# A change to a kernel

A Trainium2 kernel in raw Bass. Each change is traced through the code before it is run; then its result is given, and at the end why.

## The inputs

From the reference program:

~~~python
kernel_name = 'mk_hybrid_d1_jaxref_r8_fc9cd8'
~~~

The reference program's inputs, by name, type and shape:

~~~text
L0_attn_a_x: float32 [1, 1024, 256]
L0_attn_a_wq: float32 [2048, 256]
L0_attn_a_wk: float32 [512, 256]
L0_attn_a_wv: float32 [512, 256]
L0_attn_a_wo: float32 [256, 2048]
L0_attn_b_in_proj_w: float32 [1156, 256]
L0_attn_b_conv_w: float32 [640, 4]
L0_attn_b_conv_b: float32 [640]
L0_attn_b_dt_bias: float32 [4]
L0_attn_b_A_log: float32 [4]
L0_attn_b_D: float32 [4]
L0_attn_b_norm_w: float32 [512]
L0_attn_b_out_proj_w: float32 [256, 512]
L0_ffn_gate_w: float32 [8, 256]
L0_ffn_w_up: float32 [704, 256]
L0_ffn_w_gate: float32 [704, 256]
L0_ffn_w_down: float32 [256, 704]
L0_ffn_up_A: float32 [8, 16, 256]
L0_ffn_up_B: float32 [8, 704, 16]
L0_ffn_gate_A: float32 [8, 16, 256]
L0_ffn_gate_B: float32 [8, 704, 16]
L0_ffn_down_A: float32 [8, 16, 704]
L0_ffn_down_B: float32 [8, 256, 16]
~~~

## The kernel

This version passes the check below. Parts that the changes do not touch are left out, as marked.

~~~python
from contextlib import ExitStack
import numpy as np
import concourse.bass as bass
from concourse import mybir
F32 = mybir.dt.float32
F32R = mybir.dt.float32r
BF16 = mybir.dt.bfloat16
U16 = mybir.dt.uint16
U32 = mybir.dt.uint32
ALU = mybir.AluOpType
ACT = mybir.ActivationFunctionType
AX = mybir.AxisListType
P = 128
T = 1024
NT = T // P
D = 256
KB = D // P
# ... lines 18 to 47 left out
INNER, NH, STATE, CONV = 512, 4, 64, 4
CB = 6
INP_COLS = INNER + INNER + 2 * P
C_ID, C_AFTER, C_UPTO, C_ONES = (P * i for i in range(4))
# ... lines 52 to 55 left out
PR_CS = PR_GW + KB * EXPERTS
CS_LO, CS_RA, CS_RB, CS_LA, CS_LB = (PR_CS + n for n in (0, 1, 5, 9, 17))
PR_END = PR_CS + 25
# ... lines 59 to 63 left out
FB_DA = FB_DN + D
FB = FB_DA + ER
F_DB = F_BLK + HB * FB
F_END = F_DB + D
F_CUTS = [0] + [F_BLK + b * FB for b in range(HB + 1)] + [F_END]
M_IN, M_OUT = 0, KB * INP_COLS
M_END = M_OUT + NH * D
M_CUTS = [0, 2 * KB * P, 6 * KB * P, M_OUT, M_END]
def build(nc, ins, out, phases=4):
    ctx = ExitStack()
    with ctx:
# ... lines 75 to 82 left out
        def at(name, shape, dt, offset):
            return nc.alloc_sbuf_tensor_at(name, shape, dt, offset=offset)
# ... lines 85 to 89 left out
        par = keep("params", [P, PR_END], F32)
        x = keep("x_resid", [P, NT, D], F32)
# ... lines 92 to 104 left out
        A_W = A_PR + -(-(3 * NB_Q * KBLK * 4) // 32) * 32 + 1056
        A_Q = A_W + 32768
        A_O = A_Q + 16384
# ... lines 108 to 114 left out
        ones = cf[:, C_ONES:C_ONES + P]
        PS = ctx.enter_context(nc.psum_tensor("psum", [P, 8, 512], F32))
        def bank(i):
            return PS[:, i, :]
        xT = at("xT_hl", [P, 2, KB, T], F32R, A_X)
        xn_in_xT = at("xn", [P, 2, KB, T], F32, A_X)
        def f32(ap):
            return ap.bitcast(F32)
# ... lines 123 to 137 left out
        def layer_norm(x_ready, xt_free, banks, banks_free):
            turn = ln_turns.pop(0)
            def xn(t):
                h, i = divmod(t, HT)
                return xn_in_xT[:, i // KB, i % KB, HALF * h:HALF * h + D]
# ... lines 143 to 151 left out
            def veps_dve(e, h):
                need(e, "aggr", HT * (h + 1))
                e.tensor_scalar(veps[:, HT * h:HT * h + HT], mv[:, HT * h:HT * h + HT, 1], LN_EPS, None,
                                ALU.add).then_inc(LN["veps"], 1)
# ... lines 156 to 160 left out
            def norm_dve(e, h):
                xt_free(e, h)
                need(e, "rstd", h + 1)
                for t in range(HT * h, HT * h + HT):
                    e.tensor_scalar(xn(t), x[:, t, :], mv[:, t, 0:1], rstd[:, t:t + 1],
                                    ALU.subtract, ALU.mult).then_inc(LN["xn"], 1)
# ... lines 167 to 195 left out
        def attention():
# ... lines 197 to 201 left out
            qT = at("qT", [P, T, GROUP], F32, A_Q)
# ... lines 203 to 206 left out
            wo_hl = at("wo_hl", [P, 2, 2, GROUP, D], F32R, A_WO)
# ... lines 208 to 269 left out
            def sync(e):
                for n, name in enumerate(loads):
# ... lines 272 to 277 left out
                    if n == 3:
                        e.dma_start(cb_bits[:, :], ins["cb"]).then_inc(s_cb, 16)
                        e.dma_start(par[:, :], ins["par"]).then_inc(s_par, 16)
# ... lines 281 to 299 left out
            def pe(e):
# ... lines 301 to 386 left out
                def project(n):
# ... lines 388 to 392 left out
                    for h in range(GROUP):
                        m = three(e, bank(7)[:, 0:D], lambda w: oT_hl[:, w, h, t * P:(t + 1) * P],
# ... lines 395 to 415 left out
            def act(e):
# ... lines 417 to 433 left out
                def exps(u):
# ... lines 435 to 438 left out
                    for n in range(parts):
                        m = e.activation(p[:, n, :], p[:, n, :], ACT.Exp, bias=NEGM[0:rows, u % 4, n:n + 1],
# ... lines 441 to 454 left out
                e.activation(gw_hl[:, 0:GW_PARTS // 2], par[:, PR_GW:PR_CS], ACT.Copy).then_inc(s_gwh, 1)
# ... lines 456 to 482 left out
            def dve(e):
# ... lines 484 to 507 left out
                def row_max(u):
# ... lines 509 to 518 left out
                    e.tensor_tensor(masked, bank(u % 2)[0:rows, 0:n].rearrange("p (n k) -> p n k", n=parts),
                                    (cb[0:rows, B_M0:B_M1] if j == 0 else cb[0:rows, B_M1:B_END])
                                    .rearrange("p (n k) -> p n k", n=parts), ALU.add).then_inc(s_mask, 1)
# ... lines 522 to 524 left out
                    e.tensor_reduce(NEGM[0:rows, u % 4, 0:parts], masked, AX.X, ALU.max, negate=True).then_inc(s_max, 1)
# ... lines 526 to 534 left out
                e.tensor_tensor(gw_hl[:, GW_PARTS // 2:GW_PARTS], par[:, PR_GW:PR_CS], f32(gw_hl[:, 0:GW_PARTS // 2]),
# ... lines 536 to 546 left out
                def add(n):
# ... lines 548 to 550 left out
                    e.tensor_tensor(x[:, n % NT, :], bank(7)[:, 0:D], x[:, n % NT, :], ALU.add).then_inc(s_add, 1)
                for i in range(STEPS):
# ... lines 553 to 558 left out
                    if i in y_tile:
                        add(y_tile[i])
# ... lines 561 to 568 left out
            def pool(e):
# ... lines 570 to 578 left out
                def normalise(u):
# ... lines 580 to 582 left out
                    if units[u][1] == 0:
                        e.tensor_tensor(p, p, spread(r, P), ALU.mult).then_inc(s_nrm, 1)
# ... lines 585 to 589 left out
                    e.tensor_tensor(wide, p[:, :, SINK:KBLK], spread(r, KB_WIN), ALU.mult)
                    e.tensor_tensor(z[:, :, 0:SINK], p[:, :, 0:SINK], spread(r, SINK), ALU.mult).then_inc(s_nrm, 1)
# ... lines 592 to 629 left out
        assert A_V + 2 * F_END * 4 <= A_W and A_W + F_END * 4 <= A_Q
        F_EVENTS = dict(lg=2, lgt=2, lgr=2, lgc=2, m8=NT, ix=NT, ixf=2, hot=4, mt=1, mtT=1, gm=1, dg=1, nm=1, nmc=1, ex=SLOTS, sum=1,
                        rs=1, wt=1, wb=4, wbc=4, u=4, uhi=4, ulo=4, mk=4, mk0=2, mk1=4, um_dve=4, um_pool=12,
                        da=2, dd0=4, dd=2, dh=2, dl=2, y=2, add=4)
        F_EVENTS |= {n: 2 * HB for n in "a b d sil0 sil1 t0 t1 ch0 ch1 mix mxh mxl".split()} | dict(chh=4 * HB, chl=4 * HB)
        FS = {n: sem(f"ffn_{n}") for n in F_EVENTS}
        def ffn(tag, first, before):
            um_hl = at(f"{tag}_um", [P, 2, SLOTS, 2, 2, HALF], F32R, A_Q)
            wb = at(f"{tag}_wb", [P, SLOTS, T], F32, A_Q + 32768)
            mT = at(f"{tag}_mT", [P, 3, T], BF16, A_Q + 40960)
            hot = at(f"{tag}_hot", [P, SLOTS, NT, P], BF16, A_Q + 47104)
            U_CH = A_Q + 51200
# ... lines 642 to 712 left out
            def top(e, h):
# ... lines 714 to 723 left out
                if h:
                    e.tensor_reduce(MT, m8[:, :, 0:2].rearrange("p t k -> p k t"), AX.X, ALU.max).then_inc(FS["mt"], 1)
# ... lines 726 to 770 left out
            def pe(e):
# ... lines 772 to 791 left out
                e.matmul(bank(7)[:, P:P + 2], ones[0:2, :], DG, start=True, stop=True).then_inc(FS["nm"], 1)
                lora_a(e, 1, (1,))
                need(e, "ex", SLOTS)
                e.matmul(bank(7)[:, P + 2:P + 4], ones, SUM, start=True, stop=True).then_inc(FS["sum"], 1)
# ... lines 796 to 809 left out
                def down(i):
# ... lines 811 to 819 left out
                    if b == HB - 1:
                        m.then_inc(FS["da"], 1)
                    if h == 1 and b == 0:
                        need(e, "add", 2)
                    need(e, "mxl", i + 1)
                    for t in range(HT):
                        m = three(e, bank(4 + t // 2)[:, (t % 2) * D:(t % 2 + 1) * D],
                                  lambda w: mix_hl[:, i % 2, w, t * P:(t + 1) * P],
                                  lambda w: blk(w, b, FB_DN, D),
                                  b == 0 and t % 2 == 0, False, skip_group_check=True)
                    m.then_inc(FS["d"], 1)
                def lora_down(h):
                    weights(e, [NPIECE - 1])
                    need(e, "dl", h + 1)
                    for t in range(HT):
                        m = three(e, bank(4 + t // 2)[:, (t % 2) * D:(t % 2 + 1) * D],
                                  lambda w: d_hl[:, w, t * P:(t + 1) * P], lambda w: w_hl[:, w, F_DB:F_DB + D],
# ... lines 837 to 854 left out
            def act(e):
# ... lines 856 to 878 left out
                for s in range(SLOTS):
                    e.activation(EX[:, s, :], m8[:, :, s], ACT.Exp, bias=NM[:, s:s + 1],
                                 accum_out=SUM[:, s:s + 1]).then_inc(FS["ex"], 1)
                def silu(i, s):
                    need(e, "ab"[s], i + 1)
                    if i >= 1:
                        need(e, f"t{s}", i)
                    e.activation(sil[:, s, :], bank(i % 2), ACT.Silu).then_inc(FS[f"sil{s}"], 1)
# ... lines 887 to 890 left out
                for h in range(2):
                    silu(0, h)
# ... lines 893 to 908 left out
                for i in range(N + 1):
                    if i == HB + 2:
                        lora_hi(0)
                    if 1 <= i < N:
                        silu(i, 0)
                    if i >= 2:
                        silu(i - 1, 1)
# ... lines 916 to 925 left out
            def dve(e):
# ... lines 927 to 936 left out
                def a_lo(h):
                    for which in range(2):
                        need(e, "uhi", 2 * h + which + 1)
                        e.scalar_tensor_tensor(out=us_hl[:, h, which, LO, :], in0=bank(4 + which), scalar=ALPHA,
                                               in1=f32(us_hl[:, h, which, HI, :]), op0=ALU.mult,
# ... lines 942 to 947 left out
                def gated(i, s):
# ... lines 949 to 951 left out
                    e.tensor_tensor(tt[:, s, :], bank(2 + i % 2), sil[:, s, :], ALU.mult).then_inc(FS[f"t{s}"], 1)
# ... lines 953 to 962 left out
                for which in range(2):
                    for w in (HI, LO):
                        e.tensor_tensor(um_hl[:, 0, 0, which, w, :], f32(us_hl[:, 0, which, w, :]),
                                        mT[:, 0, half(0)], ALU.mult).then_inc(FS["um_dve"], 1)
                top(e, 1)
                need(e, "mtT", 1)
                e.tensor_reduce(GM, bank(7)[0:2, 0:P], AX.X, ALU.max, negate=True).then_inc(FS["gm"], 1)
                need(e, "gm", 1)
                e.tensor_scalar(DG, ident[0:2, 0:2], GM, None, ALU.mult).then_inc(FS["dg"], 1)
# ... lines 972 to 978 left out
                e.tensor_tensor(WT, EX, spread(RS, NT), ALU.mult).then_inc(FS["wt"], 1)
# ... lines 980 to 983 left out
                def slot(i, s):
# ... lines 985 to 993 left out
                    e.tensor_tensor(ch[:, i % 2, s, :], tt[:, s, :], wb[:, s, half(h)], ALU.mult).then_inc(FS[f"ch{s}"], 1)
# ... lines 995 to 1002 left out
                def lora_mask(h):
                    need(e, "da", h + 1)
# ... lines 1005 to 1007 left out
                    for s in range(SLOTS):
                        e.scalar_tensor_tensor(out=dd[:, s, :], in0=bank(6 + s), scalar=ALPHA, in1=mT[:, s, half(h)],
                                               op0=ALU.mult, op1=ALU.mult).then_inc(FS["dd0"], 1)
                    need(e, "dd0", 2 * (h + 1))
                    e.tensor_tensor(dd[:, 2, :], dd[:, 0, :], dd[:, 1, :], ALU.add).then_inc(FS["dd"], 1)
                    need(e, "dh", h + 1)
                    e.tensor_tensor(d_hl[:, LO, :], dd[:, 2, :], f32(d_hl[:, HI, :]), ALU.subtract).then_inc(FS["dl"], 1)
                def add(h):
                    need(e, "y", h + 1)
                    for b in range(2):
                        t = HT * h + 2 * b
                        e.tensor_tensor(x[:, t:t + 2, :], bank(4 + b).rearrange("p (t n) -> p t n", t=2),
                                        x[:, t:t + 2, :], ALU.add).then_inc(FS["add"], 1)
                for i in range(N + 1):
# ... lines 1022 to 1025 left out
                    if i == HB + 2:
                        add(0)
# ... lines 1028 to 1043 left out
                add(1)
            def pool(e):
# ... lines 1046 to 1049 left out
                def masked(h, s):
                    for which in range(2):
                        for w in (HI, LO):
                            e.tensor_tensor(um_hl[:, h, s, which, w, :], f32(us_hl[:, h, which, w, :]),
                                            mT[:, (0, 2)[s], half(h)], ALU.mult).then_inc(FS["um_pool"], 1)
# ... lines 1055 to 1062 left out
                for i in range(N):
# ... lines 1064 to 1073 left out
                    e.tensor_tensor(mix[:, i % 2, :], ch[:, i % 2, 0, :], ch[:, i % 2, 1, :], ALU.add).then_inc(FS["mix"], 1)
# ... lines 1075 to 1079 left out
            phase.update(sync=sync, pe=pe, act=act, dve=dve, pool=pool, split0=split0,
# ... lines 1081 to 1083 left out
                         x_ready=lambda e, t: need(e, "add", t // 2 + 1),
                         xt_free=lambda e, h: need(e, "a", HB * (h + 1)),
                         free=lambda e: need(e, "add", 4),
                         banks_free=lambda e: need(e, "t1", N - 1),
                         um0_done=lambda e: need(e, "b", HB), um1_done=lambda e: need(e, "b", N),
                         tt_done=lambda e: need(e, "ch1", N), base_done=lambda e: need(e, "t1", N))
            return phase
        def mixer(before):
            GAP = A_V + 2 * F_END * 4
            m_raw = at("ssd_w_raw", [P, M_END], F32, A_Q)
            W0 = 2 * KB * P
            assert M_CUTS[1] == W0 and M_CUTS[2] - M_CUTS[1] == M_CUTS[3] - M_CUTS[2] == 2 * W0
            w0 = [at(f"ssd_w0_{n}", [P, W0], F32R, o)[:, :] for n, o in (("hi", A_Q + 14336), ("lo", A_Q + 73728))]
            wz_hl = at("ssd_w_z_hl", [P, 2, 2 * W0], F32R, A_Q + 16384)
            wc_hl = at("ssd_w_conv_hl", [P, 2, 2 * W0], F32R, A_Q + 24576)
            w_out = [at(f"ssd_w_out_{n}", [P, NH * D], F32R, o)[:, :] for n, o in (("hi", GAP), ("lo", A_Q + 75776))]
            assert 4 * M_END <= 14336
            sd = at("ssd_small", [P, 13 * 32], F32, GAP + 4096)
            assert GAP + 4096 + 13 * 128 <= A_W
            zs = at("silu_z", [P, NH, T], F32, A_W + 8192)
            dt_in = at("dt_in", [P, T], F32, A_W + 24576)
            cb_pre = at("conv_cb", [P, T], F32, A_W + 28672)
            xs = at("xs", [P, NH, T], F32, A_Q + 32768)
            xsD = at("xs_D", [P, NH, T], F32, A_Q + 49152)
            bcT = at("bcT", [P, 2, T], F32, A_Q + 65536)
            halo = small[:, 0:CB * (CONV - 1)].rearrange("p (b k) -> p b k", b=CB)
            parts = small[:, 64:64 + CB * (CONV - 1)].rearrange("p (b k) -> p b k", b=CB)
            carry = small[:, 32:32 + CB * (CONV - 1)].rearrange("p (b k) -> p b k", b=CB)
            V, AV, E1, U1, L1, D1, Z1, N1, R1, SP, DT, DA, RL = (sd[:, 32 * i:32 * i + 32] for i in range(13))
            AN, VE, RI = sm[:, 0:4], sm[:, 8:16], sm[:, 16:24]
            slots = ([A_Q + 2048 * i for i in range(7)] + [A_Q + 16384 + 2048 * i for i in range(8)]
                     + [A_W + 2048 * i for i in range(4)] + [A_W + 24576, A_W + 26624, A_W + 28672])
            def pair(name, dt=F32):
                return [at(f"{name}{n}", [P, NH, P], dt, slots.pop(0))[:, :, :] for n in range(2)]
            slots = slots[2:4] + slots[6:]
            a_rep = at("a_repeated", [P, P], F32, A_Q)[:, :]
            cm = at("cumsum_hl", [P, P], F32R, A_Q + 512)[:, :]
# ... lines 1121 to 1126 stand in the diff
            g2 = [at(f"gated_sq{n}", [P, NH, P], F32, slots.pop(0))[:, :, :] for n in range(2)]
            g_hi = at("g_hi", [P, NH, P], F32R, slots.pop(0))[:, :, :]
            g_lo = at("g_lo", [P, NH, P], F32R, slots.pop(0))[:, :, :]
            st_t = at("state_decayed", [P, NH, P], F32, A_W + 30720)[:, :, :]
            assert not slots
            btok = at("b_tok", [P, 2, P], F32, A_Q + 80384)
            assert A_Q + 81408 <= 229344
            TAPS = CONV - 1
            SUMMED = NT - 2
            dst = lambda b: cb_pre[:, :] if b == 0 else xs[:, b - 2, :]
            names = ("xda cs cm rhs mb sel gs da raw wh wl bcz ip tap ipz part carry join cv sl xd dt dt_dve dt_pool dt_act de L G xt X xdd wt ce Y St st1 st y g ghi glo g2 ss "
                     "ve ri O fin bt").split()
            S = {n: sem(f"ssd_{n}") for n in names}
            ln = layer_norm(before["x_ready"], before["xt_free"], ((0, 2), (1, 3)),
                            lambda e, h: before["banks_free"](e) if h == 0 else e.wait_ge(S["ipz"], 5))
            phase = {"next": {}}
            upto = cf[:, C_UPTO:C_UPTO + P]
            DT_DONE = 11
            NB = CB + NH
            order = ([(b, 0) for b in (0, 1, 6, 7, 8, 9, 2, 3, 4, 5)]
                     + [(b, 1) for b in (1, 0, 2, 3, 4, 5, 6, 7, 8, 9)])
            IN_BANK = [0, 2, 1, 3, 6, 1, 2, 4, 5, 0, 6, 1, 3, 2, 4, 5, 6, 7, 6, 7]
            is_conv = lambda b: b != 1 and b < CB
            convs = [n for n, (b, h) in enumerate(order) if is_conv(b)]
            others = [n for n, (b, h) in enumerate(order) if not is_conv(b)]
            NC = len(convs)
            CONV_RUNS = ((0,), (1,), (2, 3), (4,), (5,), (6, 7), (8, 9))
            def cv_at(i, tap):
                done = 0
                for run in CONV_RUNS:
                    if i in run:
                        return done + (tap - 1) * len(run) + run.index(i) + 1
                    done += TAPS * len(run)
            def cv_count(i):
                return cv_at(i - 1, TAPS)
# ... lines 1162 to 1180 left out
            def w_hi_out(e):
                for h in range(NH):
                    o = M_OUT + h * D
                    m = e.activation(w_out[HI][:, h * D:(h + 1) * D], m_raw[:, o:o + D], ACT.Copy,
                                     scale=par[:, PR_NW + h:PR_NW + h + 1])
                m.then_inc(S["wh"], 1)
            def w_lo_out(e):
                e.wait_ge(S["wh"], W_ORDER.index("out") + 1)
                for h in range(NH):
                    o = M_OUT + h * D
                    m = e.scalar_tensor_tensor(out=w_out[LO][:, h * D:(h + 1) * D], in0=m_raw[:, o:o + D],
                                               scalar=par[:, PR_NW + h:PR_NW + h + 1],
                                               in1=f32(w_out[HI][:, h * D:(h + 1) * D]), op0=ALU.mult, op1=ALU.subtract)
# ... lines 1194 to 1223 left out
                    in_proj(e, n)
            def half(h):
                return slice(HALF * h, HALF * h + HALF)
            def tile(c):
                return slice(P * c, P * c + P)
            def sync(e):
                before["um0_done"](e)
                for n in range(4):
                    e.dma_start(m_raw[:, piece(n)], ins["ssd"][:, piece(n)]).then_inc(S["raw"], 16)
            def pe(e):
                for n in range(4, 7):
                    in_proj(e, n)
                before["free"](e)
                in_proj(e, 7)
                ln["tr"](e, 1)
                in_proj(e, 8)
                in_proj(e, 9)
                ln["ready"](e, 1)
                for n in range(10, 12):
                    in_proj(e, n)
                bank_taken(e, 10)
                for t in range(NT):
                    m = e.transpose(bank(7)[:, t * NH:(t + 1) * NH], dt_in[0:NH, t * P:(t + 1) * P], ident[0:NH, 0:NH])
                m.then_inc(S["dt"], 1)
                for n in range(12, 16):
                    in_proj(e, n)
                e.wait_ge(S["dt_pool"], DT_DONE)
                e.matmul(bank(0)[:, 0:P], a_rep, upto, start=True, stop=True)
                e.matmul(bank(0)[:, P:P + NT * NH], ones, a_rep[:, 0:NT * NH], start=True, stop=True).then_inc(S["cs"], 1)
                for n in range(16, 2 * NB):
                    in_proj(e, n)
                def keep_busy(n):
                    for _ in range(n):
                        e.matmul(bank(6), identb, cb[:, 0:512], start=True, stop=True)
                def decays(c):
# ... lines 1259 to 1266 stand in the diff
                    rows = rhs_cs.rearrange("p h l -> p (h l)")
                    e.matmul(bank(0), sel[:, c % 2, :], rows, start=True, stop=False)
                    e.matmul(bank(0), identb, mask_b.rearrange("p h l -> p (h l)"), start=False, stop=True)
                    e.matmul(bank(1), sel[0:2 * NT * NH, c % 2, :], rows[0:2 * NT * NH, :], start=True,
                             stop=True).then_inc(S["de"], 1)
                    if c == 0:
                        e.wait_ge(S["cv"], cv_count(8))
                        e.wait_ge(S["sl"], NC // 2)
                        e.wait_ge(S["bcz"], 1)
                    else:
                        e.wait_ge(S["bt"], c)
                    e.matmul(bank(2)[:, 0:P], bcT[:, 0, tile(c)], bcT[:, 1, tile(c)], start=True, stop=True)
                    e.transpose(bank(2)[:, P:2 * P], bcT[:, 0, tile(c)], ident).then_inc(S["G"], 1)
                    if c:
                        e.wait_ge(S["X"], c)
                    for h in range(NH):
                        m = e.transpose(bank(3)[:, tile(h)], xs[:, h, tile(c)], ident)
                    m.then_inc(S["xt"], 1)
                    if c == 0:
                        e.wait_ge(S["ipz"], len(others))
                        keep_busy(10)
                        e.wait_ge(S["cv"], cv_count(NC))
                def outputs(c):
                    e.wait_ge(S["ce"], c + 1)
                    if c:
                        e.wait_ge(S["st"], c)
                        e.wait_ge(S["y"], c)
                    e.wait_ge(S["X"], c + 1)
                    for h in range(NH):
                        m = e.matmul(bank(4)[:, tile(h)], xd[c % 2][:, h, :], wt[c % 2][:, h, :], start=h == 0,
                                     stop=c == 0 and h == NH - 1, skip_group_check=True)
                    if c:
                        for h in range(NH):
                            m = e.matmul(bank(4)[:, tile(h)], st[c % 2][:, h, :], ce[c % 2][:, h, :], start=False,
                                         stop=h == NH - 1, skip_group_check=True)
                    m.then_inc(S["Y"], 1)
                    if c < NT - 1:
                        e.wait_ge(S["xdd"], c + 1)
                        e.wait_ge(S["bt"], c + 1)
                        e.matmul(bank(5), btok[:, c % 2, :], xdd[c % 2].rearrange("p h l -> p (h l)"),
                                 start=True, stop=True).then_inc(S["St"], 1)
                def project(c):
                    if c == 0:
                        e.wait_ge(S["wl"], W_ORDER.index("out") + 1)
# ... lines 1311 to 1320 stand in the diff
                    for h in range(NH):
                        m = three(e, bank(6 + c % 2)[:, 0:D], lambda w: (g_hi, g_lo)[w][:, h, :],
                                  lambda w: w_out[w][:, h * D:(h + 1) * D], h == 0, h == NH - 1)
                    m.then_inc(S["O"], 1)
                for i in range(NT + 3):
                    if i < NT:
                        decays(i)
                    if i >= 3:
                        project(i - 3)
                    if i == NT + 1:
                        early(phase, "tr0", e)
                    if 1 <= i <= NT:
                        outputs(i - 1)
                for stage in ("logits0", "lora_a0", "logits_tr0", "base_x0"):
                    early(phase, stage, e)
            def act(e):
                def last_tap(n):
                    b, h = order[n]
                    e.wait_ge(S["ip"], n + 1)
                    if n == 0:
                        before["tt_done"](e)
                    if h == 0:
                        e.activation(halo[:, b, :], bank(IN_BANK[n])[:, HALF - TAPS:HALF], ACT.Copy)
                    tap = PR_CW + CONV * b + CONV - 1
                    e.activation(dst(b)[:, half(h)], bank(IN_BANK[n]), ACT.Identity, scale=par[:, tap:tap + 1],
                                 bias=par[:, PR_CB + b:PR_CB + b + 1]).then_inc(S["tap"], 1)
                def dt_copy(n):
                    b, h = order[n]
                    e.wait_ge(S["ip"], n + 1)
                    e.activation(dt_in[0:NH, half(h)], bank(IN_BANK[n])[0:NH, :], ACT.Copy).then_inc(S["ipz"], 1)
                def silu_z(n):
                    b, h = order[n]
                    e.wait_ge(S["ip"], n + 1)
                    e.activation(zs[:, b - CB, half(h)], bank(IN_BANK[n]), ACT.Silu).then_inc(S["ipz"], 1)
                def silu(i):
                    b, h = order[convs[i]]
                    e.wait_ge(S["cv"], cv_count(i + 1))
                    if h:
                        e.wait_ge(S["join"], CONVS.index(b) + 1)
                    if b == 0:
                        e.wait_ge(S["bcz"], 1)
                        for n, rows in enumerate((slice(STATE, P), slice(0, STATE))):
                            m = e.activation(bcT[0:STATE, n, half(h)], cb_pre[rows, half(h)], ACT.Silu)
                        m.then_inc(S["sl"], 1)
                        return
                    e.activation(dst(b)[:, half(h)], dst(b)[:, half(h)], ACT.Silu).then_inc(S["sl"], 1)
                last_tap(0)
                dt_copy(1)
                for n in range(2, 6):
                    silu_z(n)
                last_tap(6)
                last_tap(7)
                ln["hi"](e, 1)
                silu(0)
                last_tap(8)
                last_tap(9)
                silu(1)
                dt_copy(10)
                e.activation(AN, par[:, PR_AL:PR_AL + NH], ACT.Exp).then_inc(S["dt_act"], 1)
                last_tap(11)
                e.wait_ge(S["dt_dve"], 2)
                e.activation(E1, AV, ACT.Exp, scale=-1.0).then_inc(S["dt_act"], 1)
                last_tap(12)
                e.wait_ge(S["dt_pool"], 2)
                e.activation(L1, U1, ACT.Ln).then_inc(S["dt_act"], 1)
                last_tap(13)
                last_tap(14)
                silu(2)
                silu_z(16)
                silu(3)
                silu_z(17)
                silu(4)
# ... lines 1393 to 1402 stand in the diff
                        e.wait_ge(S["de"], c + 1)
                        if c >= 2:
                            e.wait_ge(S["xdd"], c - 1)
                            e.wait_ge(S["ce"], c - 1)
                        e.activation(Lm[c % 2].rearrange("p h l -> p (h l)"), bank(0), ACT.Exp).then_inc(S["L"], 1)
                        e.wait_ge(S["G"], c + 1)
                        if c >= 2:
                            e.wait_ge(S["St"], c - 1)
                        e.activation(btok[:, c % 2, :], bank(2)[:, P:2 * P], ACT.Copy).then_inc(S["bt"], 1)
                        e.activation(bank(1), bank(1), ACT.Exp).then_inc(S["L"], 1)
                        e.wait_ge(S["xt"], c + 1)
                        if c >= 2:
                            e.wait_ge(S["Y"], c - 1)
                        if c == 0:
                            e.wait_ge(S["dt_pool"], DT_DONE)
                        for h in range(NH):
                            m = e.activation(xd[c % 2][:, h, :], bank(3)[:, tile(h)], ACT.Copy,
                                             scale=DT[:, c * NH + h:c * NH + h + 1])
                        m.then_inc(S["X"], 1)
# ... lines 1422 to 1434 stand in the diff
                                     scale=par[:, PR_D + NH - 1:PR_D + NH]).then_inc(S["xda"], 1)
                    if i >= 2:
                        c = i - 2
                        e.wait_ge(S["g"], c + 1)
                        if c:
                            e.wait_ge(S["O"], c)
                        e.activation(g_hi, gy[c % 2], ACT.Copy).then_inc(S["ghi"], 1)
                        if c >= 2:
                            e.wait_ge(S["ss"], c - 1)
                        e.activation(g2[c % 2], gy[c % 2], ACT.Square).then_inc(S["g2"], 1)
                early(phase, "hi0", e)
            def dve(e):
                ln["stats"](e, *range(HT, NT))
                ln["veps"](e, 1)
                def conv(*run):
                    for n, d in enumerate(range(1, CONV)):
                        for i in run:
                            b, h = order[convs[i]]
                            src = bank(IN_BANK[convs[i]])
                            out = dst(b)[:, half(h)]
                            tap = par[:, PR_CW + CONV * b + CONV - 1 - d:PR_CW + CONV * b + CONV - d]
                            e.wait_ge(S["tap"], i + 1)
                            if n:
                                e.wait_ge(S["cv"], cv_at(i, n))
                            e.scalar_tensor_tensor(out=out[:, d:HALF], in0=src[:, 0:HALF - d], scalar=tap,
                                                   in1=out[:, d:HALF], op0=ALU.mult, op1=ALU.add).then_inc(S["cv"], 1)
                conv(0)
                ln["norm"](e, 1)
                conv(1)
                ln["lo"](e, 1)
                conv(2, 3)
                e.wait_ge(S["dt"], 1)
                e.tensor_tensor(t3(V), t3(bank(7)[:, 0:NT * NH]), repeat(par[:, PR_DTB:PR_DTB + NH], NT),
                                ALU.add).then_inc(S["dt_dve"], 1)
                e.wait_ge(S["dt_dve"], 1)
                e.scalar_tensor_tensor(out=AV, in0=V, scalar=-1.0, in1=V, op0=ALU.mult,
                                       op1=ALU.max).then_inc(S["dt_dve"], 1)
                conv(4)
# ... lines 1473 to 1490 stand in the diff
                    if i >= 4:
                        c = i - 4
                        e.wait_ge(S["O"], c + 1)
# ... lines 1494 to 1501 stand in the diff
                        e.wait_ge(S["bt"], c + 1)
                        e.wait_ge(S["L"], 2 * c + 1)
                        e.tensor_tensor(wt[c % 2], repeat(bank(2)[:, 0:P], NH), Lm[c % 2], ALU.mult).then_inc(S["wt"], 1)
                        e.wait_ge(S["L"], 2 * c + 2)
                        e.tensor_tensor(ce[c % 2], bank(1).rearrange("p (h l) -> p h l", h=NH),
                                        repeat(bcT[:, 1, tile(c)], NH), ALU.mult).then_inc(S["ce"], 1)
                    if 2 <= i < NT + 2:
# ... lines 1509 to 1514 stand in the diff
                        if c < NT - 1:
                            e.wait_ge(S["St"], c + 1)
                            add = bank(5).rearrange("p (h l) -> p h l", h=NH)
                            if c:
                                e.wait_ge(S["st1"], c)
                                e.wait_ge(S["Y"], c)
                                e.tensor_tensor(new, add, st_t, ALU.add).then_inc(S["st"], 1)
                            else:
                                e.tensor_copy(new, add).then_inc(S["st"], 1)
                        e.wait_ge(S["Y"], c + 1)
                        if c >= 2:
                            e.wait_ge(S["glo"], c - 1)
                            e.wait_ge(S["g2"], c - 1)
                        e.wait_ge(S["xd"], (NH - 1) * (1 if c < HT else 2))
                        e.wait_ge(S["xda"], 1 if c < HT else 2)
                        e.tensor_tensor(gy[c % 2], bank(4).rearrange("p (h l) -> p h l", h=NH), xsD[:, :, tile(c)],
                                        ALU.add).then_inc(S["y"], 1)
                    if i == NT + 3:
                        early(phase, "logits_copy0", e)
                    if i >= 4:
                        c = i - 4
                        e.wait_ge(S["ri"], c + 1)
                        e.scalar_tensor_tensor(out=x[:, c, :], in0=bank(6 + c % 2)[:, 0:D], scalar=RI[:, c:c + 1],
                                               in1=x[:, c, :], op0=ALU.mult, op1=ALU.add).then_inc(S["fin"], 1)
                        early(phase, "stats", e, c)
                        if c == HT - 1:
                            early(phase, "veps0", e)
                    if i == NT:
                        early(phase, "norm0", e)
                    if i == NT + 1:
                        early(phase, "lo0", e)
            t3 = lambda a: a.rearrange("p (t h) -> p t h", h=NH)
            def pool(e):
                before["free"](e)
                e.memset(bcT[:, :, :], 0.0).then_inc(S["bcz"], 1)
                ln["rstd"](e, 1)
                for i, b in enumerate(CONVS):
                    e.wait_ge(S["tap"], i + 1)
                    tap = lambda k: par[:, PR_CW + CONV * b + k:PR_CW + CONV * b + k + 1]
                    e.tensor_scalar(carry[:, b, :], halo[:, b, :], tap(0), None, ALU.mult)
                    e.tensor_scalar(parts[:, b, 0:2], halo[:, b, 1:3], tap(1), None, ALU.mult)
                    e.tensor_scalar(parts[:, b, 2:3], halo[:, b, 2:3], tap(2), None, ALU.mult).then_inc(S["part"], 1)
                    e.wait_ge(S["part"], 2 * i + 1)
                    e.tensor_tensor(carry[:, b, 0:2], carry[:, b, 0:2], parts[:, b, 0:2], ALU.add).then_inc(S["part"], 1)
                    e.wait_ge(S["part"], 2 * i + 2)
                    e.tensor_tensor(carry[:, b, 0:1], carry[:, b, 0:1], parts[:, b, 2:3], ALU.add).then_inc(S["carry"], 1)
                def make_xd(i):
# ... lines 1562 to 1564 left out
                    e.tensor_scalar(xsD[:, n, half(h)], xs[:, n, half(h)], par[:, PR_D + n:PR_D + n + 1], None,
                                    ALU.mult).then_inc(S["xd"], 1)
                done = [0]
                def step(i):
                    i.then_inc(S["dt_pool"], 1)
                    done[0] += 1
                    e.wait_ge(S["dt_pool"], done[0])
                def join(i):
                    b, h = order[convs[NC // 2 + i]]
                    out = dst(b)[:, HALF:HALF + TAPS]
                    e.wait_ge(S["cv"], cv_count(NC // 2 + i + 1))
                    e.wait_ge(S["carry"], i + 1)
                    e.tensor_tensor(out, out, carry[:, b, :], ALU.add).then_inc(S["join"], 1)
                e.wait_ge(S["dt_dve"], 2)
                step(e.tensor_scalar(RL, V, 0.0, None, ALU.max))
                e.wait_ge(S["dt_act"], 2)
                step(e.tensor_scalar(U1, E1, 1.0, None, ALU.add))
                step(e.tensor_scalar(D1, U1, -1.0, None, ALU.add))
                step(e.tensor_scalar(Z1, D1, 0.0, None, ALU.is_equal))
                step(e.tensor_tensor(N1, D1, Z1, ALU.add))
                step(e.tensor_scalar(AN, AN, -1.0, None, ALU.mult))
                e.wait_ge(S["dt_dve"], 3)
                step(e.tensor_tensor(SP, R1, E1, ALU.mult))
                e.wait_ge(S["dt_act"], 3)
                step(e.tensor_tensor(N1, L1, Z1, ALU.add))
                step(e.tensor_tensor(SP, N1, SP, ALU.mult))
                step(e.tensor_tensor(DT, SP, RL, ALU.add))
                e.wait_ge(S["wl"], len(W_ORDER))
                wide = [P, 4, NT, NH]
                step(e.tensor_tensor(a_rep.rearrange("p (q t h) -> p q t h", q=4, h=NH),
                                     DT.rearrange("p (o t h) -> p o t h", o=1, h=NH).broadcast_to(wide),
                                     AN.rearrange("p (o u h) -> p o u h", o=1, u=1).broadcast_to(wide), ALU.mult))
                e.wait_ge(S["ip"], 12)
                e.tensor_scalar(mask_b, repeat(upto, NH), -1.0, -MASKED, ALU.add, ALU.mult).then_inc(S["mb"], 1)
                join(0)
                e.wait_ge(S["cm"], 2)
                for h in range(NH):
# ... lines 1602 to 1607 stand in the diff
                    join(i + 1)
                for i in range(NT + 4):
                    if i == NT:
                        early(phase, "rstd0", e)
                    if i >= 4:
                        c = i - 4
                        e.wait_ge(S["ve"], c + 1)
# ... lines 1615 to 1620 stand in the diff
                            e.wait_ge(S["St"], c - 1)
                        e.tensor_tensor(xdd[c % 2], xd[c % 2], Lm[c % 2][:, :, P - 1:P].broadcast_to([P, NH, P]),
                                        ALU.mult).then_inc(S["xdd"], 1)
                    if c < NH - 1:
                        make_xd(NC // 2 + 1 + c)
                    if 1 <= i <= NT:
# ... lines 1627 to 1639 stand in the diff
            def banks_free2(e):
                e.wait_ge(S["ce"], NT)
                e.wait_ge(S["bt"], NT)
                e.wait_ge(S["y"], NT)
            phase.update(early_stages(ln))
            phase.update(w_hi0=w_hi0, w_lo0=w_lo0, w_hi_out=w_hi_out, w_lo_out=w_lo_out, w_hi_in=w_hi_in,
                         w_lo_z=w_lo_z, w_lo_conv=w_lo_conv, in_proj0=in_proj0, in_proj_z0=in_proj_z0)
            phase.update(sync=sync, pe=pe, act=act, dve=dve, pool=pool, spare=5, banks_free=banks_free,
                         banks_free2=banks_free2, us_free=lambda e: e.wait_ge(S["y"], NT),
                         x_ready=lambda e, t: e.wait_ge(S["fin"], t + 1),
                         xt_free=lambda e, h: e.wait_ge(S["ip"], 2 * NB),
                         free=lambda e: e.wait_ge(S["fin"], NT))
            return phase
        att = attention()
        chain = [att]
        if phases >= 2:
            chain.append(ffn("f0", True, chain[-1]))
        if phases >= 3:
            chain.append(mixer(chain[-1]))
        if phases >= 4:
            chain.append(ffn("f1", False, chain[-1]))
        for front, behind in zip(chain, chain[1:]):
            front["next"].update(behind)
        block = ctx.enter_context(nc.Block())
        @block.sync
        def _(e):
            for h in range(2):
                rows = ins["x"][HALF * h:HALF * h + HALF, :].rearrange("(t p) d -> p t d", p=P)
                e.dma_start(x[:, HT * h:HT * h + HT, :], rows).then_inc(s_x[h], 16)
                if h == 0:
                    e.dma_start(cf, ins["cf"]).then_inc(s_cf, 16)
            for ph in chain:
                ph["sync"](e)
            last = chain[-1]
            for t in range(0, NT, 2):
# ... lines 1675 to 1701 left out
def constants():
    r, c = np.arange(P)[:, None], np.arange(P)[None, :]
    cf = np.concatenate([r == c, r > c, r <= c, np.ones((P, P))], 1)
# ... lines 1705 to 1721 left out
def pack(i):
# ... lines 1723 to 1745 left out
    par = [cw.reshape(CB, P, CONV).transpose(1, 0, 2), cbias.reshape(CB, P).T,
# ... lines 1747 to 1749 left out
    return {
        "x": a["attn_a_x"].reshape(T, D), "cf": cf, "cb": cb,
        "par": np.concatenate([flat(np.ascontiguousarray(p)) for p in par], 1),
# ... lines 1753 to 1758 left out
def kernel(**inputs):
# ... lines 1760 to 1765 left out
    out = nc.dram_tensor("out_x", (T, D), F32, kind="ExternalOutput").ap()
    build(nc, ins, out)
    r = run_bass_kernel_spmd(nc, [arrays], core_ids=[0])
    return r.results[0]["out_x"].reshape(1, T, D)
~~~

## The check

Each version is built for the chip and then run in the instruction-level simulator with its race detector on. The run must end, and the outputs must be finite and agree with the reference within bounds. A version can fail by a data race, a semaphore race, a deadlock, NaN or inf, wrong values, a read of memory that it has not written, or a refusal by the build. The simulator fills memory that was never written with NaN and refuses most reads of bytes that still belong to an earlier tile.

## Change 1, to the kernel above

~~~diff
--- before.py
+++ after.py
@@ -1121,6 +1121,7 @@
             rhs_cs = at("cumsum_rhs", [P, NH, P], F32R, A_Q + 1024)[:, :, :]
             sel = at("cumsum_sel", [P, 2, P], F32R, A_Q + 3072)
             mask_b = at("mask_bf16", [P, NH, P], BF16, A_Q + 73728)[:, :, :]
+            g2s = at("gated_sq_sum", [P, 2, P], F32, A_Q + 74752)
             Lm, xd, xdd, wt = (pair(n) for n in ("decay", "x_dt", "x_dt_decay", "w_mix"))
             CONVS = [0] + list(range(2, CB))
             ce, st, gy = (pair(n) for n in ("c_exp", "state", "gated"))
@@ -1259,8 +1260,8 @@
                     e.wait_ge(S["sel"], c + 1)
                     if c == 0:
                         e.wait_ge(S["rhs"], 1)
-                        e.wait_ge(S["da"], 1)
                         e.wait_ge(S["mb"], 1)
+                        e.wait_ge(S["cm"], 3)
                         e.wait_ge(S["cv"], cv_count(6))
                     else:
                         e.wait_ge(S["ce"], c)
@@ -1311,10 +1312,11 @@
                     if c >= 2:
                         e.wait_ge(S["fin"], c - 1)
                     folded = c < SUMMED
-                    e.wait_ge(S["gs"] if folded else S["g2"], 2 * (c + 1) if folded else c + 1)
+                    e.wait_ge(S["gs" if folded else "g2"], c + 1)
                     heads = 1 if folded else NH
                     for h in range(heads):
-                        m = e.matmul(bank(6 + c % 2)[:, D:D + 1], g2[c % 2][:, h, :], ones[:, 0:1], start=h == 0,
+                        squares = g2s[:, c % 2, :] if folded else g2[c % 2][:, h, :]
+                        m = e.matmul(bank(6 + c % 2)[:, D:D + 1], squares, ones[:, 0:1], start=h == 0,
                                      stop=h == heads - 1)
                     m.then_inc(S["ss"], 1)
                     e.wait_ge(S["glo"], c + 1)
@@ -1393,10 +1395,10 @@
                 silu_z(18)
                 last_tap(15)
                 silu_z(19)
-                silu(5)
-                silu(6)
-                e.wait_ge(S["cm"], 2)
-                e.activation(DA, bank(0)[:, P:P + NT * NH], ACT.Exp).then_inc(S["da"], 1)
+                for i in range(NC // 2, NC):
+                    silu(i)
+                e.wait_ge(S["cm"], 3)
+                e.activation(DA, DA, ACT.Exp).then_inc(S["da"], 1)
                 for i in range(NT + 2):
                     c = i
                     if c < NT:
@@ -1422,13 +1424,12 @@
                     if 2 <= i <= NT - 1:
                         c = i - 1
                         e.wait_ge(S["st"], c)
+                        if c == 1:
+                            e.wait_ge(S["da"], 1)
                         for h in range(NH):
                             m = e.activation(st_t[:, h, :], st[c % 2][:, h, :], ACT.Copy,
                                              scale=DA[:, c * NH + h:c * NH + h + 1])
                         m.then_inc(S["st1"], 1)
-                    if i == 0:
-                        for n in range(7, NC):
-                            silu(n)
                     if i in (0, HT - 1):
                         h = i // (HT - 1)
                         e.activation(xsD[:, NH - 1, half(h)], xs[:, NH - 1, half(h)], ACT.Copy,
@@ -1473,18 +1474,12 @@
                 e.wait_ge(S["dt_pool"], 5)
                 e.reciprocal(R1, N1).then_inc(S["dt_dve"], 1)
                 conv(5)
-                def select(c):
-                    if c >= 2:
-                        e.wait_ge(S["de"], c - 1)
-                    e.tensor_scalar(sel[:, c % 2, :], f32(cm), par[:, CS_LA + c:CS_LA + c + 1],
-                                    par[:, CS_LB + c:CS_LB + c + 1], ALU.mult, ALU.add).then_inc(S["sel"], 1)
                 e.wait_ge(S["cs"], 1)
                 e.tensor_copy(cm, bank(0)[:, 0:P]).then_inc(S["cm"], 1)
                 e.wait_ge(S["cm"], 1)
                 e.scalar_tensor_tensor(out=cm, in0=f32(cm), scalar=par[:, CS_LO:CS_LO + 1], in1=bank(0)[:, 0:P],
                                        op0=ALU.mult, op1=ALU.add).then_inc(S["cm"], 1)
-                e.wait_ge(S["cm"], 2)
-                select(0)
+                e.tensor_copy(DA, bank(0)[:, P:P + NT * NH]).then_inc(S["cm"], 1)
                 conv(6, 7)
                 conv(8, 9)
                 for i in range(NT + 4):
@@ -1494,8 +1489,6 @@
                         e.tensor_scalar(VE[:, c:c + 1], bank(6 + c % 2)[:, D:D + 1], 1.0 / INNER, 1e-5, ALU.mult,
                                         ALU.add).then_inc(S["ve"], 1)
                     c = i
-                    if c + 1 < NT:
-                        select(c + 1)
                     if c < NT:
                         if c >= 2:
                             e.wait_ge(S["Y"], c - 1)
@@ -1509,6 +1502,12 @@
                         c = i - 2
                         e.wait_ge(S["ghi"], c + 1)
                         e.tensor_tensor(g_lo, gy[c % 2], f32(g_hi), ALU.subtract).then_inc(S["glo"], 1)
+                        if c < SUMMED:
+                            e.wait_ge(S["g2"], c + 1)
+                            if c >= 2:
+                                e.wait_ge(S["ss"], c - 1)
+                            e.tensor_reduce(g2s[:, c % 2, :], g2[c % 2].rearrange("p h l -> p l h"), AX.X,
+                                            ALU.add).then_inc(S["gs"], 1)
                     if 1 <= i <= NT:
                         c = i - 1
                         new = st[(c + 1) % 2]
@@ -1602,6 +1601,12 @@
                     m = e.tensor_scalar(rhs_cs[:, h, :], f32(cm), par[:, CS_RA + h:CS_RA + h + 1],
                                         par[:, CS_RB + h:CS_RB + h + 1], ALU.mult, ALU.add)
                 m.then_inc(S["rhs"], 1)
+                def select(c):
+                    if c >= 2:
+                        e.wait_ge(S["de"], c - 1)
+                    e.tensor_scalar(sel[:, c % 2, :], f32(cm), par[:, CS_LA + c:CS_LA + c + 1],
+                                    par[:, CS_LB + c:CS_LB + c + 1], ALU.mult, ALU.add).then_inc(S["sel"], 1)
+                select(0)
                 join(1)
                 for i in range(1, NH):
                     make_xd(i)
@@ -1615,6 +1620,7 @@
                         e.tensor_tensor(RI[:, c:c + 1], VE[:, c:c + 1], minus_half[:, 0:1], ALU.pow).then_inc(S["ri"], 1)
                     c = i
                     if c < NT - 1:
+                        select(c + 1)
                         e.wait_ge(S["X"], c + 1)
                         e.wait_ge(S["L"], 2 * c + 1)
                         if c >= 2:
@@ -1627,13 +1633,6 @@
                         c = i - 1
                         e.wait_ge(S["y"], c + 1)
                         e.tensor_tensor(gy[c % 2], gy[c % 2], zs[:, :, tile(c)], ALU.mult).then_inc(S["g"], 1)
-                    if 2 <= i < SUMMED + 2:
-                        c = i - 2
-                        e.wait_ge(S["g2"], c + 1)
-                        q = g2[c % 2]
-                        e.tensor_tensor(q[:, 0:2, :], q[:, 0:2, :], q[:, 2:4, :], ALU.add).then_inc(S["gs"], 1)
-                        e.wait_ge(S["gs"], 2 * c + 1)
-                        e.tensor_tensor(q[:, 0, :], q[:, 0, :], q[:, 1, :], ALU.add).then_inc(S["gs"], 1)
             def banks_free(e):
                 e.wait_ge(S["L"], 2 * NT)
                 e.wait_ge(S["st"], NT - 1)
~~~

### Trace

1. Hunks in order.
 - Setup: new `g2s` [P,2,P] F32 at A_Q+74752.
 - PE `decays(0)`: the wait on `da` becomes `cm` >= 3.
 - PE `project`: `gs` is counted once per chunk, and the stationary operand is `g2s` for c < 6.
 - ACT, before its loop: `silu(5)` to `silu(9)` all run there, then an in-place Exp of DA after `cm` 3.
 - ACT, in its loop: a `da` wait is added at c == 1, and the late `silu(7..9)` at i == 0 is removed.
 - DVE: `select` is removed, a copy of bank 0 columns into DA is added as the third `cm`, and `tensor_reduce` writes `g2s` with a `gs` increment.
 - Pool: `select` moves here, and the two-step fold of g2 is removed.

2. Space for `g2s`. It takes 2*128*4 = 1024 bytes, A_Q+74752 to 75776. `mask_b` is 4*128*2 = 1024 bytes from 73728 and ends at 74752. `bcT` ends at 73728, and low `w_out` starts at 75776. The overlap is with low `w0` (512*4 bytes from 73728). That holds blocks 0 and 1, which `order` uses at n = 0, 1, 10 and 11. The first `g2s` write is at DVE i = 2, after `ghi`, which follows PE's `outputs(0)`. PE issues that after all of `in_proj`, and matmuls complete in order, so the old operand is dead.

3. Is bank 0 safe without the `da` wait? After `cs`, its readers are now three DVE instructions: the copy to `cm`, the scalar_tensor_tensor, and `e.tensor_copy(DA, bank(0)[:, P:P + NT * NH])`. Each increments `cm`, so PE's `e.wait_ge(S["cm"], 3)` covers them all before `decays(0)` writes bank 0. ACT no longer reads that copy in PSUM. Pool's `cm` >= 2 wait still means a finished `cm`, since VectorE is strict FIFO and it is the only incrementer.

4. DA. DVE writes slot 11 of `sd`; ACT waits for `cm` 3, applies Exp in place and increments `da`. The first use as a scale is at i = 2, c = 1, behind `if c == 1: e.wait_ge(S["da"], 1)`. The Trainium skill warns that a same-engine scale operand can be read stale on ScalarE; this wait handles that. Later chunks follow on the same engine.

5. Can the hoisted silus block ACT? NC = 10. `silu(5..9)` need `cv_count(6..10)` and `join` 1 to 5. DVE runs `conv(5)`, then the `cm` work, then `conv(6, 7)` and `conv(8, 9)` before its loop; `last_tap(15)`, the tenth, precedes the silus. Pool runs `join(0)`, rhs, `select(0)`, `join(1)`, and then `make_xd(1..3)` alternating with `join(2..4)`, all before its loop. The waits inside `make_xd` are left out, but the printed calls 1 to 3 concern first-half blocks, whose `silu(1..4)` come earlier on ACT. Nothing printed in this set waits for ACT's loop, so no cycle appears.

6. What do the silus overwrite or read late? `silu(5)` reads the second half of `cb_pre`, which shares bytes with `st_t` (A_W+30720). `st_t` is written at i = 2, later on ACT. The second halves of `xs` and `bcT` are now ready earlier than before; PE at c = 4 waits for `X` 4 and `bt` 4, both from later ACT instructions.

7. `select` on Pool. Its operands `cm`, `par` and `sel` are all in SBUF, so the engine may access them; its dtypes match the `rhs_cs` instruction above it. `cm` is ready by Pool's earlier `cm` >= 2 wait. `select(0)` increments `sel` to 1; loop trip 0 makes `select(1)`, and trip 6 makes `select(7)` for a total of 8. PE's `decays(c)` wants c + 1. Reuse: `select(2)` waits `de` 1, which `decays(0)` raised; `select(7)` waits `de` 6, from `decays(5)`.

8. Does Pool's queue order create a cycle there? Take `decays(6)`: it needs `sel` 7, made on Pool trip 5. That trip first waits for `ve` 2, which DVE trip 5 issues after `O` 2, from `project(1)` on PE trip 4. Pool trip 4 ended with `y` 4, from DVE trip 4 after `Y` 4, from `outputs(3)` on PE trip 4. Both precede `decays(6)`. For c = 1, `sel` 2 is produced before Pool waits on `X`. The dependence always points backward.

9. The reduction. Input `g2[c % 2]` viewed as "p l h" is [P,128,4] and the X axis sums four heads into [P,128], the shape of `g2s[:, c % 2, :]`. It is a VectorE free-axis reduction in fp32, with the four partition lanes' data staying in place. PE then uses [128,128] as stationary against `ones[:, 0:1]`, one matmul with start and stop both true; summing over partitions gives the same total as four heads did.

10. Ordering of `g2` and `g2s`. At c = 0 DVE waits `g2` 1 and raises `gs` 1, which `project(0)` awaits. At c = 2 DVE waits `ss` 1, raised when `project(0)` had read slot 0. At c = 5 it waits `ss` 4, and `gs` reaches 6. `project(6)` and `project(7)` use `g2` 7 and 8 directly. ACT's rewrite of `g2[c%2]` waits `ss` c-1; PE raised that only after `gs` c-1, or DVE's finished read, so the transitive ordering holds.

11. Could DVE's new waits deadlock? At DVE i = 4 (c = 2), `ss` 1 comes from `project(0)` at PE trip 3, needing `gs` 1 from DVE trip 2. `g2` 3 comes from ACT trip 4, which needs `O` 2, from `project(1)` at PE trip 4, needing `gs` 2 and `glo` 2 from DVE trip 3. PE's `decays(4)` before it needs `ce` 4, also trip 3. At the last folded trip i = 7, `g2` 6 needs `O` 5, from `project(4)` on PE trip 7, needing `gs` 5 from DVE trip 6. PE's `outputs(6)` needs nothing later than DVE trip 7's `ce` 7 at trip 6 and `y` 6. No cycle.

12. Other listeners: no printed line still waits on `gs` at 2 per chunk, and none on a DVE `select`. The following ffn's allocations inside A_Q are partly left out; its printed `us_free` gate, `y` 8, follows `Y` 8, and `project(5)`, the last reader of `g2s`, precedes `outputs(7)` on PE.

13. Weighing: no fault was followed to an end. The riskiest new access is DVE's `g2s` rewrite against PE's earlier read, closed by `e.wait_ge(S["ss"], c - 1)`; the removed `da` wait is closed by `cm` 3. The forecast is that the version passes, with residual doubt over left-out lines.

Verdict before the run: it passes the check (chance of passing: 88 in 100).

### Result

The version passed the check. It also gave the right result on a Trainium2 chip.

## Why change 1 passed

A near version failed with a data race:

~~~text
PsumBankConflict: PSUM bank conflict (core 0): PE WRITE(psum) and the earlier DVE READ(psum) both use PSUM bank 0, partitions 0-31, and nothing orders them: the earlier instruction is DVE instruction #583 and engine PE is only synchronized with DVE instructions through #582.
Prior Instruction I-6469 : DVE TensorCopy out=[dt.float32@ssd_small_101_set+352:[[416, 128], [1, 32]]] in=[dt.float32@psum_set+128:[[4096, 128], [1, 32]]]  update:S[ssd_cm]++1
[cut]
~~~

From that version to this one:

~~~diff
--- before.py
+++ after.py
@@ -1262,4 +1262,5 @@
                         e.wait_ge(S["rhs"], 1)
                         e.wait_ge(S["mb"], 1)
+                        e.wait_ge(S["cm"], 3)
                         e.wait_ge(S["cv"], cv_count(6))
                     else:
@@ -1424,4 +1425,6 @@
                         c = i - 1
                         e.wait_ge(S["st"], c)
+                        if c == 1:
+                            e.wait_ge(S["da"], 1)
                         for h in range(NH):
                             m = e.activation(st_t[:, h, :], st[c % 2][:, h, :], ACT.Copy,
~~~

Bank 0 is the weak place. After `cs`, DVE's last read of it is `e.tensor_copy(DA, bank(0)[:, P:P + NT * NH])`, which raises `cm` to 3. PE then overwrites the bank with `e.matmul(bank(0), sel[:, c % 2, :], rows, ...)`. The line `e.wait_ge(S["cm"], 3)` in `decays(0)` puts the copy first.

The near version lacks that wait, and its run names the copy: a DVE TensorCopy into `ssd_small` +352 (32*11, the slot of `DA`), reading `psum` +128, with `S[ssd_cm]++1`. PE is synchronised only through #582, one instruction before #583. Likely #582 is the `scalar_tensor_tensor` that raises `cm` to 2: Pool waits `cm` 2 and then raises `rhs`, on which PE waits. In the kernel before the change, ACT read the bank into `DA`, and PE's wait on `da` ordered it.

The rule is in the message and in the Trainium skill's PSUM page: two engines on one bank and quadrant need a semaphore between them. That page says the chip reports a collision and mostly returns wrong data to the reader; no chip run of the near version is shown.

The trace in hindsight. The forecast was right. Step 3 decided it: it lists the three DVE readers of bank 0 and closes them with `cm` 3; the near version's message names the third.

Step 11 is false in "DVE trip 7's ce 7 at trip 6": `ce` 7 is made for c = 6, on DVE trip 6. Its conclusion stands, since `outputs(6)` comes after `project(4)` on PE trip 7.

Step 6 is wrong that the second half of `bcT` is ready earlier: `silu(5)`, which writes it, stands where it stood, and only `silu(7..9)` moved. Step 9's "four partition lanes" is wrong too: there are 128 lanes, and each sums its own four heads. Neither slip changes the verdict.

Step 5 guessed at the waits inside `make_xd`, which are left out. Step 12 left part of the ffn's allocations open. The pass settles both doubts for the simulator, and the right chip result agrees. Step 13 ranks the `g2s` rewrite as riskiest; the bank 0 read was where a near version broke.

To carry over. When a PSUM read moves to another engine and the semaphore that guarded the bank is dropped, find the last reader and check that the next matmul into that bank waits for that reader's own increment or for a later one that covers it, not for the one before it.
